# A change to a kernel

A Trainium2 kernel in Tile. Each change is traced through the code before it is run; then its result is given, and at the end why.

## The inputs

The reference program's inputs, by name, type and shape:

~~~text
x: float32 [4, 512, 128, 64]
L0_conv_ln_attn_g: float32 [8192]
L0_conv_ln_attn_b: float32 [8192]
L0_conv_ln_freq_g: float32 [8192]
L0_conv_ln_freq_b: float32 [8192]
L0_conv_ln_time_g: float32 [8192]
L0_conv_ln_time_b: float32 [8192]
L0_conv_Wk: float32 [8192, 64]
L0_conv_Wv: float32 [8192, 64]
L0_conv_Wr: float32 [8192, 64]
L0_conv_Wo: float32 [64, 8192]
L0_conv_w_decay: float32 [64]
L0_conv_freq_W: float32 [64, 64, 3]
L0_conv_freq_b: float32 [64]
L0_conv_time_W: float32 [8192, 1, 3]
L0_conv_time_b: float32 [8192]
L0_conv_time_ln_g: float32 [8192]
L0_conv_time_ln_b: float32 [8192]
L0_conv_ffn_W1: float32 [64, 256]
L0_conv_ffn_b1: float32 [256]
L0_conv_ffn_W2: float32 [256, 64]
L0_conv_ffn_b2: float32 [64]
L1_conv_w_real: float32 [64, 128, 128]
L1_conv_w_imag: float32 [64, 128, 128]
~~~

## The kernel

This version passes the check below. Parts that the changes do not touch are left out, as marked.

~~~python
from contextlib import ExitStack, nullcontext
import numpy as np
import concourse.bass as bass
import concourse.tile as tile
from concourse import mybir
from concourse.masks import make_identity
from concourse._compat import with_exitstack
F32 = mybir.dt.float32
AF = mybir.ActivationFunctionType
ALU = mybir.AluOpType
PSUM = bass.MemoryType.PSUM
DRAM = bass.MemoryType.DRAM
P = 128
T = 512
NF = 128
H = 64
D = NF * H
NCH = D // P
SL = 512
NS = D // SL
NPR = NCH // 2
NT = T // P
S = 64
FF = 4 * H
M = 128
KMA = 25
HALO = KMA // 2
TURN = 16
MODES = np.concatenate([np.arange(0, M, 4), np.arange(2, M, 4), np.arange(1, M, 2)])
HALVES = np.arange(D).reshape(-1, 2, 2, 2, H)
HALVES[:, 1] = HALVES[:, 1, :, ::-1].copy()
HALVES = HALVES.reshape(D)
EPS = 1e-5
# ... lines 34 to 60 left out
):
    B = x.shape[0]
    dram = ctx.enter_context(tc.tile_pool(name="dram", bufs=1, space=DRAM))
    x4 = [dram.tile([T, D], F32, tag=f"x4_{b}", name=f"x4_{b}") for b in range(B)]
    after = layer0(tc, dram, x, xt, vecs, wkvr, wo, wdec, wconv, fbias, w1, fb1, w2, fb2, x4)
    layer1(tc, x4, wri, dftv, dftu, dftd, dfte, idfte, idfto, avg, avgh, out, after)
@with_exitstack
def layer0(ctx, tc, dram, x, xt, vecs, wkvr, wo, wdec, wconv, fbias, w1, fb1, w2, fb2, x4):
    nc = tc.nc
    B = x.shape[0]
    x2d = [dram.tile([NCH, P, T], F32, tag=f"x2_{b}", name=f"x2_{b}") for b in range(B)]
    tod = [dram.tile([NCH, P, T], F32, tag=f"to_{b}", name=f"to_{b}") for b in range(B)]
    cgd = dram.tile([NCH, 2, P], F32, tag="cgd", name="cgd")
    decay = ctx.enter_context(tc.tile_pool(name="decay", bufs=1))
    fr = ctx.enter_context(tc.tile_pool(name="fr", bufs=3))
    wxp = ctx.enter_context(tc.tile_pool(name="wxp", bufs=2))
    const = ctx.enter_context(tc.tile_pool(name="const", bufs=1))
    bk = ctx.enter_context(tc.tile_pool(name="bk", bufs=2))
    rowp = ctx.enter_context(tc.tile_pool(name="rowp", bufs=1))
    tiny = ctx.enter_context(tc.tile_pool(name="tiny", bufs=2))
    ps_a = ctx.enter_context(tc.tile_pool(name="ps_a", bufs=1, space=PSUM))
    ps_c = ctx.enter_context(tc.tile_pool(name="ps_c", bufs=1, space=PSUM))
    ps_s = ctx.enter_context(tc.tile_pool(name="ps_s", bufs=1, space=PSUM))
    ps_m = ctx.enter_context(tc.tile_pool(name="ps_m", bufs=1, space=PSUM))
    ps_p = ctx.enter_context(tc.tile_pool(name="ps_p", bufs=1, space=PSUM))
    def two(pool, tag):
        return pool.tile([P, 2, SL], F32, tag=tag, name=tag)
    ident = const.tile([P, P], F32, name="ident")
    make_identity(nc, ident)
    mhalf = const.tile([P, NT], F32, name="mhalf")
    nc.gpsimd.memset(mhalf, -0.5)
    ones = const.tile([P, 32], F32, name="ones")
    nc.gpsimd.memset(ones, 1.0)
    pick = const.tile([P, 2], F32, name="pick")
# ... lines 95 to 97 left out
    onesd = const.tile([P, 1], F32, name="onesd")
    nc.gpsimd.memset(onesd, 1.0 / D)
    def load(name, src):
        t = const.tile(list(src.shape), F32, name=name)
        nc.scalar.dma_start(t, src)
        return t
# ... lines 104 to 111 left out
    sel = fr.tile([P, 2, 2, S], F32, name="sel", bufs=1)
    for k in range(2):
        for i in range(2):
            nc.vector.tensor_copy(sel[:, k, i, :], ident[:, k * S : (k + 1) * S])
    nc.scalar.activation(dec, dec, AF.Exp)
    nc.scalar.activation(dec, dec, AF.Exp, scale=-1.0)
    decb = decay.tile([P, T + 2 * P], F32, name="decb")[:, 0:T]
    nc.vector.tensor_copy(decb, dec.to_broadcast([P, T]))
    cgs = [fr.tile([P, P], F32, name=f"cg{k}", bufs=1) for k in range(3)]
    for cg in cgs:
        nc.gpsimd.memset(cg, 0.0)
    at_one = const.tile([P, 2], F32, name="at_one")
    nc.vector.tensor_reduce(at_one[:, 0:1], ident.rearrange("p (q k) -> p q k", k=32)[:, :, 1], mybir.AxisListType.X, ALU.add)
    nc.vector.tensor_scalar(at_one[:, 1:2], at_one[:, 0:1], -1.0, 1.0, ALU.mult, ALU.add)
    cbias = const.tile([P, NCH], F32, name="cbias")
    tb_all = vec[:, TB, :]
    fix = vec[:, G3 : B3 + 1, :].rearrange("p k c -> p c k")
    AHEAD = 14
    halves = [slice(0, H), slice(H, P)]
    def neighbours(q, c):
        return (c - 1, q), (c + 1, 1 - q)
    def rows_of(q, d):
        return 1 - q if d < 0 else q
    def prepare():
        both = rowp.tile([P, SL], F32, tag="rg", name="both")[:, 0:P].rearrange("p (k c) -> p k c", k=2)
        pcs = two(ps_c, "c"), two(ps_m, "m")
        for k, v in ((0, G2), (1, B2)):
            for r in range(2):
                for q in range(2):
# ... lines 141 to 143 left out
                    nc.tensor.matmul(
                        o[:, at], lhsT=wc_sb[:, q, 0:P], rhs=src[:, at], start=q == 0, stop=True,
                        skip_group_check=True,
                    )
                for q in range(2):
                    j = r if q == 0 else 1 - r
                    for d, n in neighbours(q, 0):
                        first, last = 2 * q + j, 2 * q + j + NCH - 4
                        first, last = first + 4 * (first + d < 0), last - 4 * (last + d >= NCH)
                        qn = (first + d) // 2 % 2
                        rs = halves[rows_of(qn, d)]
                        nc.tensor.matmul(
                            pcs[r][halves[n], k, first : last + 1 : 4], lhsT=wc_sb[rs, qn, P:],
                            rhs=vec[rs, v, first + d : last + d + 1 : 4], start=False, stop=True,
                            skip_group_check=True,
                        )
        for r in range(2):
# ... lines 161 to 165 left out
        pg = two(ps_c, "c")
        nc.tensor.transpose(pg[:, 0, 0:P], both.rearrange("p k c -> p (k c)"), ident)
        cgt = rowp.tile([P, SL], F32, tag="state", name="cgt")[:, 0:P]
        nc.vector.tensor_copy(cgt, pg[:, 0, 0:P])
        for k in range(2):
            nc.scalar.dma_start(cgd[:, k, :], cgt[k * NCH : (k + 1) * NCH, :])
        t012 = rowp.tile([P, SL], F32, tag="rg", name="t012")[:, 0 : 3 * NCH].rearrange("p (k c) -> p k c", k=3)
# ... lines 173 to 183 left out
    sums = {}
    def rsqrt(rs, var):
        nc.gpsimd.tensor_scalar(rs, var, EPS, None, ALU.add)
        nc.gpsimd.tensor_tensor(rs, rs, mhalf, ALU.pow)
    def cols(name):
        return tiny.tile([P, NT], F32, tag=name, name=name)
    def spread(ps, col):
        for t in range(NT):
            nc.tensor.matmul(
                ps[:, t * P : (t + 1) * P], lhsT=col[:, t : t + 1].to_broadcast([P, P]), rhs=ident,
                start=True, stop=True,
            )
    def add_up(st, i, pair, squares, first, last):
        for j in range(2):
            for k, src in ((0, pair), (1, squares)):
                q = 2 * j + k
                nc.tensor.matmul(
                    st[32 * q : 32 * q + 32, :], lhsT=ones, rhs=src[:, j, :],
                    start=first, stop=last,
                )
    def finish(st, bank, tag):
        s_sb = rowp.tile([P, SL], F32, tag="s", name="s_sb")
        nc.scalar.copy(s_sb, st)
        yield CHAIN
        pm = bank()
# ... lines 209 to 213 left out
        me = tiny.tile([P, NT, 2], F32, tag=f"me{tag}", name="me")
        nc.vector.tensor_copy(me.rearrange("p t k -> p (t k)"), pm[:, 0 : 2 * NT])
        return me[:, :, 0], me[:, :, 1]
    def moments(mean, square, tag):
        var, rs, mrs = cols(f"var{tag}"), cols(f"rs{tag}"), cols(f"mrs{tag}")
        nc.vector.tensor_tensor(var, mean, mean, ALU.mult)
        nc.vector.tensor_tensor(var, square, var, ALU.subtract)
        rsqrt(rs, var)
        nc.vector.tensor_tensor(mrs, mean, rs, ALU.mult)
        return rs, mrs
    def rows(bank, a, b, names):
        both = rowp.tile([P, 2, SL], F32, tag=names, name=names)
        for k, col in enumerate((a, b)):
            pb = bank()
            spread(pb, col)
            nc.scalar.copy(both[:, k, :], pb)
            yield CHAIN
        return both[:, 0, :], both[:, 1, :]
    def pair_of(row):
        return row.unsqueeze(1).to_broadcast([P, 2, SL])
    def load_x(b, i):
        xp = fr.tile([P, 2, SL], F32, tag="xp", name="xp")
        nc.sync.dma_start(xp, xt[b, 2 * i : 2 * i + 2].rearrange("c p t -> p c t"))
        return xp
    def spare(tag, n):
        if tag in ("wk", "wx"):
            return wxp.tile([P, 2, n], F32, tag=tag, name=tag, bufs=2 if tag == "wk" else 3)
        return fr.tile([P, 2, n], F32, tag=tag, name=tag, bufs=4 if tag == "z" else 3)
    def c_bank():
        return two(ps_c, "c")
    def of_a():
        return two(ps_a, "a")[:, 0, :]
    def of_p():
        return ps_p.tile([P, SL], F32, tag="p", name="p")
    projected = {}
    scanned = {}
    carried = {}
    causal = {}
    scale = {}
    opened = {}
    ahead = {}
    begin = {}
    free_s = [True]
    feeding = [False]
    held = [False]
    narrowly = set()
    last_fetch = [None]
    after = {"sync": []}
    def project(b):
        pa = two(ps_m, "m") if b == 1 else two(ps_a, "a")
        held[0] = b == 1
        if b == 0:
            psum_w = ps_p.tile([P, SL], F32, tag="p", name="psum_w")
        stt = rowp.tile([P, NT, NS, 6], F32, tag="stt", name="stt")
        def token_major(i, xk):
            s, h = i // 2, i % 2 * 2
            nc.sync.dma_start(
                xk, x[b, h * P : (h + 2) * P, s * SL : (s + 1) * SL].rearrange("(t p) d -> p t d", p=P)
            )
            return xk
        def statistics(i, xk):
            s, h = i // 2, i % 2 * 2
            for t in range(2):
                stats = nc.vector.bn_stats(stt[:, h + t, s, :], xk[:, t, :])
                if b > 1:
                    tc.keep_in_program_order(stats)
        def weights(i):
            if i < NPR:
                w = spare("wx", SL).rearrange("p k n -> p (k n)").rearrange("p (c s) -> p c s", c=4)
                nc.sync.dma_start(w, wkvr[2 * i : 2 * i + 4, :, 0 : 4 * S].rearrange("c p s -> p c s"))
                for k in range(2):
                    ws[i + k] = w[:, 2 * k : 2 * k + 2, :]
        def scale_weights(i, wq, pinned=False):
            for j in range(2):
                w = wq[:, j, 0 : 3 * S]
                scaled = nc.vector.tensor_scalar_mul(w, w, vec[:, G1, 2 * i + j : 2 * i + j + 1])
                if pinned:
                    tc.keep_in_program_order(scaled)
        ws, xps, xks = {}, {}, {}
        if b > 1:
            weights(0)
            with tc.issue_after(begin[project]):
                for k in range(2):
                    scale_weights(k, ws[k])
            xps[0] = load_x(b, 0)
        for i in range(NPR):
            first, last = i == 0, i == NPR - 1
            if b > 1:
                xks[i] = token_major(i, two(bk, "sq" if i % 2 else "x2"))
                if i % 2 == 0:
                    weights(i + 2)
                if not last:
                    xps[i + 1] = load_x(b, i + 1)
                wq, xp = ws.pop(i), xps.pop(i)
                for k in (i - 2, NPR - 2, NPR - 1) if last else (i - 2,):
                    if k in xks:
                        statistics(k, xks.pop(k))
            else:
                if b == 0:
                    wq, xk = two(fr, "x1")[:, :, 0 : 4 * S + 3], spare("z", SL)
                else:
                    wq, xk = spare("wk", 4 * S), spare("wx", SL)
                n = 4 * S + 2 * (b == 0)
                nc.sync.dma_start(wq[:, :, 0 : n], wkvr[2 * i : 2 * i + 2, :, 0 : n].rearrange("c p s -> p c s"))
                xp = load_x(b, i)
                xks[i] = token_major(i, xk)
                for k in (i - b, NPR - 1) if last else (i - b,):
                    if k in xks:
                        statistics(k, xks.pop(k))
            if b == 0:
                nc.gpsimd.memset(wq[:, :, n:], 1.0)
                for j in range(2):
                    c = 2 * i + j
                    w = wq[:, j, :]
                    nc.tensor.matmul(
                        psum_w[0 : S + 2, 0 : 4 * S + 3], lhsT=w[:, 3 * S : 4 * S + 2], rhs=w,
                        start=c == 0, stop=c == NCH - 1,
                    )
            if b < 2:
                scale_weights(i, wq)
            for j in range(2):
                for k in range(2):
                    nc.tensor.matmul(
                        pa[:, k, :], lhsT=wq[:, j, k * P : (k + 1) * P], rhs=xp[:, j, :],
                        start=first and j == 0, stop=last and j == 1,
                    )
                if b > 1 and j == 1 and i + 2 < NPR:
                    scale_weights(i + 2, ws[i + 2], True)
                yield 1.0
        kvrg = rowp.tile([P, 2, SL], F32, tag="kvrg", name="kvrg")
        nc.scalar.copy(kvrg, pa)
        held[0] = False
        projected[b] = (kvrg, stt, psum_w) if b == 0 else (kvrg, stt)
    def scan(b):
        kvrg, stt, *left = projected.pop(b)
        bank = of_p if b == 1 else of_a
        rs, sq = cols("rs1"), cols("sq1")
        mean = cols("mean1")
        var = cols("var1")
        mv = tiny.tile([P, NT, 2], F32, tag="mv", name="mv")
        for t in range(NT):
            nc.vector.bn_aggr(mv[:, t, :], stt[:, t, :, :])
        nc.vector.tensor_copy(mean, mv[:, :, 0])
        nc.vector.tensor_tensor(sq, mean, mean, ALU.mult)
        nc.vector.tensor_tensor(sq, sq, mv[:, :, 1], ALU.add)
        nc.vector.tensor_copy(var, mv[:, :, 1])
        rsqrt(rs, var)
        if b == 0:
            psum_w, = left
            w_sb = rowp.tile([P, SL], F32, tag="rg", name="w_sb")
            nc.vector.tensor_copy(w_sb[0 : S + 2, 0 : 4 * S + 3], psum_w[0 : S + 2, 0 : 4 * S + 3])
            twice = rowp.tile([P, SL], F32, tag="state", name="twice")
            t4 = twice[S : S + 2, 0 : 6 * S].rearrange("p (q i s) -> p q i s", i=2, s=S)
            for i in range(2):
                nc.vector.tensor_copy(t4[:, :, i, :], w_sb[S : S + 2, 0 : 3 * S].rearrange("p (q s) -> p q s", s=S))
            pw = bank()
            for q in range(3):
                nc.tensor.matmul(
                    pw[:, 2 * q : 2 * q + 2], lhsT=twice[S : S + 2, 2 * S * q : 2 * S * (q + 1)],
                    rhs=ident[S : S + 2, S : S + 2], start=True, stop=True,
                )
            pq = pw[:, P : P + S + 3]
            nc.tensor.matmul(
                pq, lhsT=sel[0:S, 0, :, :].rearrange("p i s -> p (i s)"), rhs=w_sb[0:S, 3 * S : 4 * S + 3],
                start=True, stop=True,
            )
            gw = sums["gw"] = const.tile([P, 3], F32, name="gw")
            bw = sums["bw"] = const.tile([P, 3], F32, name="bw")
            pw3 = pw[:, 0:6].rearrange("p (q k) -> p q k", k=2)
            nc.vector.tensor_scalar_mul(gw, pw3[:, :, 0], -1.0)
            nc.vector.tensor_copy(bw, pw3[:, :, 1])
            qo = sums["qo"] = const.tile([P, S + 1], F32, name="qo")
            nc.vector.tensor_copy(qo[S:P, 0:S], pq[S:P, 0:S])
            nc.vector.tensor_scalar_mul(qo[S:P, S:], pq[S:P, S + 2 :], 1.0 / D)
        gw, bw, qo = sums["gw"], sums["bw"], sums["qo"]
        rb, mb = yield from rows(bank, rs, mean, "rm" if b > 1 else "rm3")
        if b == 0:
            kv = two(fr, "x1")
        else:
            kv = spare("wx", SL)
        for k in range(2):
            pk = bank()
            nc.tensor.matmul(
                pk, lhsT=sel[:, k, :, :].rearrange("p i s -> p (i s)"), rhs=kvrg[:, 0, :],
                start=True, stop=True,
            )
            nc.vector.scalar_tensor_tensor(kv[:, k, :], mb, gw[:, k : k + 1], pk, ALU.mult, ALU.add)
            nc.vector.tensor_tensor(kv[:, k, :], kv[:, k, :], rb, ALU.mult)
            yield CHAIN
        pr = bank()
        nc.tensor.matmul(
            pr, lhsT=sel[0:S, 0, :, :].rearrange("p i s -> p (i s)"), rhs=kvrg[0:S, 1, :],
            start=True, stop=True,
        )
        rg = rowp.tile([P, SL], F32, tag="rg", name="rg")
        nc.vector.scalar_tensor_tensor(rg, mb, gw[:, 2:3], pr, ALU.mult, ALU.add)
        nc.vector.tensor_tensor(rg, rg, rb, ALU.mult)
        nc.scalar.activation(rg, rg, AF.Sigmoid, bias=bw[:, 2:3])
        nc.vector.tensor_scalar(kv[:, 1, :], kv[:, 1, :], bw[:, 1:2], None, ALU.add)
        nc.vector.scalar_tensor_tensor(kv[:, 0, :], kv[:, 0, :], bw[:, 0:1], kv[:, 1, :], ALU.add, ALU.mult)
        state = rowp.tile([P, SL], F32, tag="state", name="state")
        nc.vector.tensor_tensor_scan(state, decb, kv[:, 0, :], 0.0, ALU.mult, ALU.add)
        rst = rowp.tile([P, SL], F32, tag="rst", name="rst", bufs=2)
        nc.vector.tensor_tensor(rst, rg, state, ALU.mult)
        yield CHAIN
        pq = bank()
        nc.tensor.matmul(pq[S:P, :], lhsT=qo[S:P, 0:S], rhs=rst[S:P, :], start=True, stop=True)
        hs = rowp.tile([P, SL], F32, tag="rg", name="hs")
        nc.vector.scalar_tensor_tensor(hs[S:P, :], kvrg[S:P, 1, :], 2.0, pq[S:P, :], ALU.mult, ALU.add)
        nc.vector.tensor_tensor(hs[S:P, :], hs[S:P, :], rst[S:P, :], ALU.mult)
        yield CHAIN
        pe = bank()
        for t in range(NT):
            tt = slice(t * P, (t + 1) * P)
            nc.tensor.matmul(pe[:, t : t + 1], lhsT=rst[S:P, tt], rhs=qo[S:P, S:], start=True, stop=True)
            nc.tensor.matmul(pe[:, NT + t : NT + t + 1], lhsT=hs[S:P, tt], rhs=onesd[S:P, :], start=True, stop=True)
        mean2 = cols("mean2")
        nc.vector.tensor_tensor(mean2, pe[:, 0:NT], mean, ALU.add)
        nc.vector.tensor_tensor(sq, pe[:, NT : 2 * NT], sq, ALU.add)
        rs, mrs = moments(mean2, sq, 2)
        scanned[b] = rst, rs, mrs
        yield CHAIN
    def attend_and_convolve(b):
        rst, rs, mrs = scanned.pop(b)
        rb, mb = yield from rows(of_a, rs, mrs, "rm4" if b == 1 else "rm")
        whole = b == 0
        if not whole:
            nc.vector.tensor_scalar(mb, mb, at_one[:, 1:2], at_one[:, 0:1], ALU.mult, ALU.add)
        x1s, zs, ws, waiting = {}, {}, {}, {}
        def attend(i):
            xp = load_x(b, i)
            wo_sb = fr.tile([P, P], F32, tag="wo", name="wo_sb")
            nc.sync.dma_start(wo_sb, wo[:, i, :])
            at = two(ps_a, "a")
            for j in range(2):
                for hs in halves:
                    nc.tensor.matmul(
                        at[hs, j, :], lhsT=wo_sb[halves[j], hs], rhs=rst[halves[j], :], start=True, stop=True
                    )
            x1 = x1s[i] = fr.tile([P, 2, SL], F32, tag="x1", name="x1")
            nc.vector.tensor_tensor(x1, at, xp, ALU.add)
            z = fr.tile([P, 2, SL], F32, tag="z", name="z", bufs=4)
            for j in range(2):
                zs[2 * i + j] = z[:, j, :]
            nc.vector.tensor_tensor(z, x1, pair_of(rb), ALU.mult)
            if whole:
                nc.vector.tensor_tensor(z, z, pair_of(mb), ALU.subtract)
        def scaled(i):
            for j in range(2 * (not whole)):
                at = H * (j ^ i % 2)
                nc.sync.dma_start(cgs[i % 3][at : at + 2, :], cgd[2 * i + j])
            wcs = fr.tile([P, 2, P + H], F32, tag="wcs", name="wcs")
            for j in range(2):
                c = 2 * i + j
                ws[c] = wcs[:, j, :]
                nc.scalar.mul(wcs[:, j, :], wc_sb[:, i % 2, :], vec[:, G2, c : c + 1])
        def convolve(i):
            cv = c_bank() if i % 2 or held[0] else two(ps_m, "m")
            for j in range(2 * (not whole)):
                rs = halves[j ^ i % 2]
                for hs in halves:
                    nc.tensor.matmul(
                        cv[hs, j, :], lhsT=cgs[i % 3][rs, hs], rhs=mb[rs, :], start=True, stop=False
                    )
            def own(start):
                for j in range(2):
                    c = 2 * i + j
                    nc.tensor.matmul(cv[:, j, :], lhsT=ws[c][:, 0:P], rhs=zs[c], start=start, stop=True, skip_group_check=whole)
            edge = whole and i in (0, NPR - 1)
            if edge:
                own(True)
            for j in range(2):
                c = 2 * i + j
                for n, h in neighbours(i % 2, c):
                    if 0 <= n < NCH:
                        rs = halves[rows_of(n // 2 % 2, n - c)]
                        nc.tensor.matmul(
                            cv[halves[h], j, :], lhsT=ws[n][rs, P:], rhs=zs[n][rs, :],
                            start=whole and not edge, stop=whole, skip_group_check=whole,
                        )
            if not edge:
                own(False)
            if whole:
                for j in range(2):
                    c = slice(2 * i + j, 2 * i + j + 1)
                    nc.scalar.activation(cv[:, j, :], cv[:, j, :], AF.Gelu_apprx_tanh, bias=cbias[:, c])
            else:
                nc.scalar.activation(cv, cv, AF.Gelu_apprx_tanh)
            x2 = two(bk, "x2")
            whole_x2 = nc.vector.tensor_tensor(x2, cv, x1s.pop(i), ALU.add)
            if i == NPR - 2:
                begin[project] = whole_x2.ins
            nc.gpsimd.dma_start(x2d[b][2 * i : 2 * i + 2].rearrange("c p t -> p c t"), x2)
            sq2 = bk.tile([P, 2, SL], F32, tag="sq", name="sq2")
            nc.scalar.activation(sq2, x2, AF.Square)
            for c in (2 * i - 2, 2 * i - 1):
                zs.pop(c, None)
                ws.pop(c, None)
            if i + 2 < NPR:
                scaled(i + 2)
            waiting[i] = x2, sq2
        for i in range(NPR + 3):
            while begin[attend_and_convolve] < b + (min(i, 3) - 3) / 4:
                yield BLOCKED
            if i < 2:
                scaled(i)
            if i < NPR:
                attend(i)
                yield 1.0
            if 1 < i < NPR + 2:
                convolve(i - 2)
                yield 5.0
            while i == 3 and feeding[0]:
                yield BLOCKED
            if i == 3:
                st = ps_s.tile([P, SL], F32, tag="s", name="st")
                free_s[0] = False
            if i > 2:
                add_up(st, i - 3, *waiting.pop(i - 3), i == 3, i == NPR + 2)
                yield 1.0
            if b == 0 and i >= NPR and i < NPR + 2:
                begin[attend_and_convolve] = b + (0.25 if i == NPR else 0.75)
        begin[attend_and_convolve], free_s[0] = b + 1, True
        mean3, sq3 = yield from finish(st, of_a, 3)
        carried[b] = moments(mean3, sq3, 3)
    def fetch(tag, src, b, i):
        t = bk.tile([P, 2, SL], F32, tag=tag, name=tag, bufs=3 if tag == "kx" else 2)
        last_fetch[0] = nc.sync.dma_start(t, src[b][2 * i : 2 * i + 2].rearrange("c p t -> p c t"))
        return t
    def normed(b, i, x2, xr, rb, mb, pinned=False):
        nc.sync.dma_start(x2, x2d[b][2 * i : 2 * i + 2].rearrange("c p t -> p c t"))
        first = nc.vector.tensor_tensor(xr, x2, pair_of(rb), ALU.mult)
        if pinned:
            tc.keep_in_program_order(first)
        nc.vector.tensor_tensor(xr, xr, pair_of(mb), ALU.subtract)
    def tapped(b, i, xr, to, pinned=False):
        for j in range(2):
            c = slice(2 * i + j, 2 * i + j + 1)
            nc.scalar.activation(
                to[:, j, :], xr[:, j, :], AF.Identity, bias=tb_all[:, c], scale=vec[:, W2, c]
            )
            for k, w in ((1, W1), (2, W0)):
                tap = nc.vector.scalar_tensor_tensor(
                    to[:, j, k:], xr[:, j, : SL - k], vec[:, w, c], to[:, j, k:], ALU.mult, ALU.add
                )
                if pinned and j == 0 and k == 1:
                    tc.keep_in_program_order(tap)
        cc = slice(2 * i, 2 * i + 2)
        nc.gpsimd.tensor_tensor(to[:, :, 0:2], to[:, :, 0:2], fix[:, cc, :], ALU.add)
        nc.gpsimd.dma_start(tod[b][cc].rearrange("c p t -> p c t"), to)
    def convolve_ahead(b, bank):
        rb, mb = yield from rows(bank, *carried[b], "rm3")
        ahead[b] = rb, mb
        for i in range(AHEAD):
            xr = spare("x1", SL)
            normed(b, i, xr, xr, rb, mb, True)
            yield
            tapped(b, i, xr, spare("z", SL), True)
            yield
    def convolve_time(b):
        bank = of_a if b == B - 1 else of_p
        made = AHEAD if b in ahead else 0
        moment = carried.pop(b)
        if made:
            rb, mb = ahead.pop(b)
        else:
            rb, mb = yield from rows(bank, *moment, "rm" if b == B - 1 else "rm3")
        st = bank()
        waiting, added = [], 0
        n = NPR - made
        for k in range(n + 2):
            while waiting and waiting[0][0] == k - 2:
                add_up(st, 0, *waiting.pop(0)[1:], added == 0, added == NPR - 1)
                added += 1
            if k < n:
                if b == B - 1:
                    x2, xr, to, sq = spare("xp", SL), spare("x1", SL), spare("z", SL), two(bk, "sq")
                else:
                    x2 = bk.tile([P, 2, SL], F32, tag="kx", name="x2", bufs=3)
                    xr, to = two(bk, "kd"), bk.tile([P, 2, SL], F32, tag="k3", name="to", bufs=3)
                    sq = bk.tile([P, 2, SL], F32, tag="sq4", name="sq4", bufs=2)
                normed(b, made + k, x2, xr, rb, mb, made > 0 and k < 4)
                tapped(b, made + k, xr, to)
                nc.scalar.activation(sq, to, AF.Square)
                waiting.append((k, to, sq))
                i = k * made // n
                if i != (k + 1) * made // n:
                    to = fetch("kh", tod, b, i)
                    sq = bk.tile([P, 2, SL], F32, tag="mid", name="sq5", bufs=4)
                    nc.scalar.activation(sq, to, AF.Square)
                    waiting.append((k, to, sq))
            yield 7.0 * (NPR + 2) / (n + 2)
        mean, sq = yield from finish(st, bank, 4)
        causal[b] = moments(mean, sq, 4)
        if b == B - 1:
            yield CHAIN
    def residual(b, i):
        rb, mb = scale[b]
        x2 = fetch("kx", x2d, b, i)
        to = fetch("kh", tod, b, i)
        d = two(bk, "kd")
        nc.vector.tensor_tensor(d, to, pair_of(rb), ALU.mult)
        nc.vector.tensor_tensor(d, d, pair_of(mb), ALU.subtract)
        return x2, d
    def add_residual(b, i, x2, d):
        x3 = spare("z", SL) if b == B - 1 and i < 2 else bk.tile([P, 2, SL], F32, tag="k3", name="x3", bufs=3)
        for j in range(2):
            c = slice(2 * i + j, 2 * i + j + 1)
            tc.keep_in_program_order(nc.scalar.activation(
                d[:, j, :], d[:, j, :], AF.Identity, bias=vec[:, B4, c], scale=vec[:, G4, c]
            ))
        nc.vector.tensor_tensor(x3, d, x2, ALU.add)
        return x3
    def open_feed(b):
        last = b == B - 1
        scale[b] = yield from rows(of_a if last else of_p, *causal.pop(b), "rm3" if last else "rm4")
        opened[b] = {}
        for i in range(2):
            opened[b][i] = add_residual(b, i, *residual(b, i))
            yield CHAIN
    def feed_forward(b):
        x3s = opened.pop(b)
        mids, x4s, obs, sums2 = {}, {}, {}, {}
        lag = 1 if b + 2 < B else 2
        turn = [0]
        while not free_s[0]:
            yield BLOCKED
        feeding[0] = True
        def unit():
            turn[0] ^= 1
            return two(ps_m, "m") if turn[0] else c_bank()
        def widen(i, q):
            x3 = x3s[i]
            pm = unit()
            for h in range(2):
                for j in range(2):
                    nc.tensor.matmul(
                        pm[halves[j], h, :], lhsT=w1_sb[halves[h], q * H : (q + 1) * H], rhs=x3[halves[h], j, :],
                        start=True, stop=True,
                    )
            mid = mids[i, q] = bk.tile([P, 2, SL], F32, tag="mid", name="mid", bufs=4)
# ... lines 655 to 657 left out
        def narrow(i, q):
            if q == 0:
                sums2[i] = of_p(), ps_s.tile([P, SL], F32, tag="s", name="pb")
            mid = mids.pop((i, q))
            for h in range(2):
                for j in range(2):
                    nc.tensor.matmul(
                        sums2[i][j][halves[h], :], lhsT=w2_sb[halves[j], q, :], rhs=mid[halves[j], h, :],
                        start=q == 0, stop=q == 3,
                    )
# ... lines 668 to 673 left out
            else:
                x4s[i] = [bk.tile([P, SL], F32, tag="x4t", name="x4t", bufs=3) for _ in range(2)]
            for j, pa in enumerate(sums2.pop(i)):
                summed = nc.vector.scalar_tensor_tensor(x4s[i][j], pa, fb2_sb, x3[:, j, :], ALU.add, ALU.add)
            if i == NPR - 3:
                after["vector"] = summed.ins
        def store(i):
            pt = unit()
            for j, x4t in enumerate(x4s.pop(i)):
                for t in range(NT):
                    nc.tensor.transpose(pt[:, j, t * P : (t + 1) * P], x4t[:, t * P : (t + 1) * P], ident)
            s = i // 2
            if i % 2 == 0:
                obs[s] = bk.tile([P, NT, SL], F32, tag="ob", name="ob")
            o = obs[s][:, :, i % 2 * 2 * P : (i % 2 + 1) * 2 * P].rearrange("p t (j w) -> p j t w", j=2)
            pt = pt.rearrange("p j (t w) -> p j t w", t=NT)
            if i % 2:
                for h in range(2):
                    nc.scalar.copy(o[:, :, :, halves[1 - h]], pt[:, :, :, halves[h]])
                nc.gpsimd.dma_start(
                    x4[b][:, s * SL : (s + 1) * SL].rearrange("(t p) d -> p t d", p=P), obs.pop(s)
                )
            else:
                nc.scalar.copy(o, pt)
        early = None
        done = 0.0
# ... lines 700 to 702 left out
        for i in range(NPR + lag):
            if i >= lag:
                store(i - lag)
            for q in range(4):
                done += quarter
                if i < NPR:
                    if q < 2:
                        widen(i, q + 2)
                    elif i + 1 < NPR:
                        widen(i + 1, q - 2)
                    if i + 2 < NPR and q == 1:
                        coming = residual(b, i + 2)
                        if b == B - 1 and i % 4 == 2:
                            after["sync"].append(last_fetch[0].ins)
                    if i + 2 < NPR and q == 3:
                        x3s[i + 2] = add_residual(b, i + 2, *coming)
                    narrow(i, q)
                if q == 3 and b + 2 < B and i > 1:
                    early = early or convolve_ahead(b + 1, lambda: unit()[:, 0, :])
                    next(early, None)
                if q == 3 or narrowly:
                    yield done
                    done = 0.0
        feeding[0] = False
    CHAIN = 6.0
    BLOCKED = -1.0
    def run(b, stages):
        for stage, share in stages:
            for weight in stage(b):
                if weight == CHAIN or stage is attend_and_convolve:
                    narrowly.add((stage, b))
                elif weight != BLOCKED:
                    narrowly.discard((stage, b))
                yield BLOCKED if weight == BLOCKED else weight * share / whole[stage]
            narrowly.discard((stage, b))
    def in_turn(leads, *pairs):
        at, running = [0.0, 0.0], [None, None]
        def step(k):
            n = int(at[k])
            b, *stages = pairs[n][k]
            if running[k] is None:
                first = stages[0][0]
                if first in needed and b not in needed[first]:
                    return False
                running[k] = run(b, stages)
            share = next(running[k], None)
            if share == BLOCKED:
                return False
            if share is None:
                running[k] = None
# ... lines 753 to 756 left out
        while min(at) < len(pairs):
            n = int(at[0])
            lead = leads[n] + (leads[n + 1] - leads[n]) * (at[0] - n) if n < len(pairs) else 0.0
            k = 1 if at[1] < at[0] + lead else 0
            if at[k] >= len(pairs) or not step(k):
                step(1 - k)
    def nothing(b):
        yield 1.0
    J, Z, A, C, O, F = project, scan, attend_and_convolve, convolve_time, open_feed, feed_forward
# ... lines 766 to 788 left out
def layer1(ctx, tc, x4, wri, dftv, dftu, dftd, dfte, idfte, idfto, avg, avgh, out, after):
    nc = tc.nc
    B = len(x4)
    CG = 4
    G = 2
    dft = ctx.enter_context(tc.tile_pool(name="dft", bufs=1))
    slabs = ctx.enter_context(tc.tile_pool(name="slabs", bufs=2))
    io = ctx.enter_context(tc.tile_pool(name="io", bufs=2))
    const = ctx.enter_context(tc.tile_pool(name="const1", bufs=1))
    spec = ctx.enter_context(tc.tile_pool(name="spec", bufs=1))
    ps = ctx.enter_context(tc.tile_pool(name="ps", bufs=4, space=PSUM))
    def load(pool, eng, name, src):
        t = pool.tile(list(src.shape), F32, name=name)
        eng.dma_start(t, src)
        return t
# ... lines 804 to 811 left out
    NG = H // CG
    NP = G * NS // 2
    def pair():
        return ps.tile([P, 2, SL], F32, tag="a", name="a", bufs=2)
    def bank():
        return ps.tile([P, SL], F32, tag="b", name="b", bufs=4)
    def by_c(row):
        return row.rearrange("p (a c l) -> p a l c", c=H, l=2)
    def by_n(row):
        return row.rearrange("p (a l c) -> p a l c", c=H, l=2)
    def by_f(row):
        return row.rearrange("p (a l c) -> p c a l", c=H, l=2)
    def slab(b, s):
        xin = slabs.tile([P, NT, SL], F32, tag="big", name="xin", bufs=5)
        nc.sync.dma_start(
            xin, x4[b][:, s * SL : (s + 1) * SL].rearrange("(c p) d -> p c d", p=P)
        )
        return xin
    def shifted_blocks(b, g, i):
        xin = slabs.tile([P, 2, 2 * SL], F32, tag="big", name="xin", bufs=5)
        c = slice(g * 2 * SL, (g + 1) * 2 * SL)
        later = x4[b][P - TURN : T - TURN, c].rearrange("(c p) d -> p c d", p=P)
        if i == 0:
            nc.sync.dma_start(xin[TURN:P, 0, :], x4[b][0 : P - TURN, c])
            nc.sync.dma_start(xin[0:TURN, 0, :], x4[b][T - TURN : T, c])
            nc.sync.dma_start(xin[:, 1, :], later[:, 1, :])
        else:
            nc.sync.dma_start(xin, later[:, 0:3:2, :])
        return xin
    def behind(b, n, ins):
        return tc.issue_after(ins) if b == 0 and n < 5 else nullcontext()
    def butterflies(b0, n):
        b, g = divmod(n, NS // 2)
        b += b0
        edge = io.tile([P, SL], F32, tag="edge", name="edge")
        us, vs, ts = [], [], []
        made = None
        two = 1 if g == NS // 4 else 2
# ... lines 850 to 854 left out
        for i, xin in enumerate(xins):
            at = 2 * g + i
            if i == 0:
                sides = [xin[0 : 2 * TURN, 0, k * SL : (k + 1) * SL] for k in range(2)]
                with behind(b, at, after["scalar"]):
                    for k, q in ((0, 32), (1, H), (1, H + 32)):
                        nc.scalar.copy(edge[q : q + 2 * TURN, :], sides[k])
            v = slabs.tile([P, 2, SL], F32, tag="uv1", name="v")
            u = io.tile([P, 2, SL], F32, tag="uv0", name="u")
# ... lines 864 to 870 left out
        for op in (ALU.add, ALU.subtract):
            t = io.tile([P, 2, SL], F32, tag="ev", name="ev")
# ... lines 873 to 877 left out
    def products(b0, n, xf, two, edge, first, us, vs, ts):
# ... lines 879 to 883 left out
        for i in range(2):
            for k in range(2):
                for r in range(2):
                    h = 1 - r
                    nc.tensor.matmul(
                        pf[k][r][h * H : (h + 1) * H, :], lhsT=dftd_sb[:, i, r, :], rhs=vs[i][:, k, :],
                        start=(i == 0), stop=False,
                    )
        for i in range(2 * (2 - two)):
            for r in range(2):
                nc.tensor.matmul(
                    pf[1][r][r * H : (r + 1) * H, :], lhsT=dftu_sb[:, i, r, :], rhs=us[i][:, 1, :],
                    start=(i == 0), stop=False,
                )
        for k in range(two):
            for i in range(2):
                for r in range(2):
                    q = r * H + i * H // 2
                    nc.tensor.matmul(
                        pf[k][r][q : q + H // 2, :], lhsT=dftv_sb[:, i, r, :], rhs=ts[i][:, k, :],
                        start=True, stop=False,
                    )
        for k in range(2):
            for r in range(2):
                at = slice(k * H + 32 * r, k * H + 32 * r + 2 * TURN)
                for h in range(2):
                    hs = slice(h * H, (h + 1) * H)
                    nc.tensor.matmul(
                        pf[k][r][hs, :], lhsT=dfte_sb[at, hs], rhs=edge[at, :] if k + r else first,
                        start=False, stop=True,
                    )
        for k in range(2):
            s = 2 * g + k
            slab_of = xf[:, :, :, b, 4 * s : 4 * s + 4]
            copy = nc.vector.tensor_copy if k == 1 and n == NP - 1 else nc.scalar.copy
            copy(slab_of[:, 0], by_f(pf[k][0]))
            for h in range(2):
                rows, turned = slice(h * H, (h + 1) * H), slice((1 - h) * H, (2 - h) * H)
                copy(slab_of[rows, 1], by_f(pf[k][1][turned]))
    def transform(b0, xf, pair0):
        for n in range(NP):
            *_, made = pair0 if n == 0 else butterflies(b0, n)
            products(b0, n, xf, *made)
        return made[-1][1]
    def mix(xf, last):
        N = G * NF
# ... lines 930 to 932 left out
        def fetch_weights(g):
            w = ws[g] = slabs.tile([P, 4, CG, M], F32, tag="big", name="w", bufs=5)
            nc.sync.dma_start(w[:, 0:2], wri[:, g])
            return w
        def load_weights(g):
            w = fetch_weights(g)
            nc.gpsimd.tensor_tensor(w[:, 2], w[:, 0], w[:, 1], ALU.subtract)
            nc.gpsimd.tensor_tensor(w[:, 3], w[:, 0], w[:, 1], ALU.add)
        def differ(g):
            d = ds[g] = slabs.tile([P, CG, N], F32, tag="uv1", name="d")
            c = slice(CG * g, CG * g + CG)
            nc.vector.tensor_tensor(d, xc[:, 0, c], xc[:, 1, c], ALU.subtract)
        def common(g):
# ... lines 946 to 951 left out
            first = io.tile([P, 2, SL], F32, tag="uv0", name="first")
            other = io.tile([P, 2, SL], F32, tag="ev", name="other")
            for at in range(4):
                nc.scalar.copy(first[at * q : (at + 1) * q], pk[at // 2 * q : (at // 2 + 1) * q])
            nc.scalar.copy(other[0:H], pk[H:P])
            turns[g] = pk, (first, other)
        def whole(g, k, terms, y, c):
            for i, parts in enumerate(terms):
                for at, (r, of, m) in enumerate(parts[k]):
                    nc.tensor.matmul(
                        y[at * q : (at + 1) * q, c % 2 * N : (c % 2 + 1) * N],
                        lhsT=ws[g][:, of, c, m * q : (m + 1) * q], rhs=xc[:, r, CG * g + c, :],
                        start=i == 0, stop=i + 1 == len(terms),
                    )
        quads = (((0, 0), (1, 0), (0, 1), (1, 1)), ((0, 2), (0, 3), (1, 2), (1, 3)))
        def own(g):
            terms = [[[(r, 2 + r, m) for r, m in part] for part in quads]]
            py = pys[g] = [[bank(), bank()] for _ in range(2)]
            for k in range(2):
                for c in range(CG):
                    whole(g, k, terms, py[k][c // 2], c)
        def alone(g):
            terms = [[[(0, r, m) for r, m in part] for part in quads], [[(1, 2 - 2 * r, m) for r, m in part] for part in quads]]
            py = [[bank(), bank()] for _ in range(2)]
            for k in range(2):
                for c in range(CG):
                    whole(g, k, terms, py[k][c // 2], c)
            for k in range(2):
                for j in range(2):
                    nc.scalar.copy(
                        xc[:, k, CG * g + 2 * j : CG * g + 2 * j + 2].rearrange("p c n -> p (c n)"), py[k][j]
                    )
        def second_turn(g):
            pk, (_, other) = turns[g]
            turned[g] = nc.vector.tensor_copy(other[H:P], pk[H:P])
        def join(g, ks=(0, 1)):
            for k in ks:
                turn = turns[g][1][k]
                for j in range(2):
                    y = xc[:, k, CG * g + 2 * j : CG * g + 2 * j + 2].rearrange("p c n -> p (c n)")
                    joined[g] = nc.vector.tensor_tensor(y, pys[g][k][j], turn[:, j, :], ALU.add)
        w = fetch_weights(0)
        nc.gpsimd.tensor_scalar(w[:, 2], w[:, 1], -1.0, 0.0, ALU.mult, ALU.add)
        gate = io.tile([1, 1], F32, tag="gate", name="gate", bufs=1)
# ... lines 996 to 1024 left out
    def invert(b0, xf, ahead):
        halves, blocks = {}, {}
        def even_waves(n):
            evs = pair()
            for h in range(2):
                hs = slice(h * H, (h + 1) * H)
                nc.tensor.matmul(evs[:, h, :], lhsT=idfte_sb[hs, :], rhs=slab_of(n)[hs, 0], start=True, stop=True)
            return evs
        def slab_of(n):
            b, s = divmod(n, NS)
            return xf[:, :, :, b, 4 * s : 4 * s + 4].rearrange("p r c a l -> p r a c l")
        def odd_waves(n):
            ods = pair()
            for i in range(2):
                nc.tensor.matmul(ods[:, i, :], lhsT=idfto_sb[:, i, :], rhs=slab_of(n)[:, 1], start=True, stop=True)
            return ods
        def join(n, evs, ods):
            even = io.tile([P, 2, SL], F32, tag="ev", name="even")
            two = io.tile([P, SL], F32, tag="even", name="two")
            nc.scalar.copy(two, evs[:, 1, :])
            halves[n] = []
            for i, op in enumerate((ALU.add, ALU.subtract)):
                nc.vector.tensor_tensor(even[:, i, :], evs[:, 0, :], two, op)
            for i in range(2):
                pm = (slabs if i else io).tile([P, 2, SL], F32, tag=f"uv{i}", name="pm")
                for k, op in enumerate((ALU.add, ALU.subtract)):
                    nc.vector.tensor_tensor(pm[:, k, :], even[:, i, :], ods[:, i, :], op)
                halves[n].append(pm)
        def fetch(n):
            b, s = divmod(n, NS)
            c = slice(s * SL, (s + 1) * SL)
            xin = slab(b0 + b, s)
            halo = io.tile([P, SL], F32, tag="edge", name="halo")
# ... lines 1058 to 1065 left out
        def within(n, js):
            xin, _, po = blocks[n]
            if n == G * NS - 1:
                po += [whole[:, k, :] for whole in (pair(), pair()) for k in range(2)]
            for j in js:
                if n < G * NS - 1:
                    po.append(bank())
                nc.tensor.matmul(po[j], lhsT=avg_sb[:, j, :], rhs=xin[:, j, :], start=True, stop=False)
        def across(n):
            b, s = divmod(n, NS)
            xin, halo, po = blocks.pop(n)
            for j in range(NT):
                at = slice(32 * j, 32 * j + (HALO if j in (0, NT - 1) else 2 * HALO))
                nc.tensor.matmul(po[j], lhsT=avgh_sb[at, :], rhs=halo[at, :], start=False, stop=True)
            pm = halves.pop(n)
            begun = None
            for j in (1, 3, 0, 2):
                with tc.issue_after(begun.ins) if begun else nullcontext():
                    nc.vector.tensor_tensor(by_n(xin[:, j, :]), by_n(po[j]), by_c(pm[j % 2][:, j // 2, :]), ALU.add)
                if j == 3 and n == G * NS - 1:
                    begun = next(ahead)
            nc.gpsimd.dma_start(
# ... lines 1088 to 1105 left out
    with tc.manual_schedule(engines={nc.tensor.engine}):
        ahead = butterflies(0, 0)
        for b0 in range(0, B, G):
            xf = spec.tile([P, 2, H, G, NF // 2, 2], F32, tag="xf", name="xf")
# ... lines 1110 to 1126 left out
    at = np.concatenate([np.arange(T - TURN, T), np.arange(TURN)])
# ... lines 1128 to 1136 left out
    tiles = [slice(i * P, (i + 1) * P) for i in range(NT)]
# ... lines 1138 to 1140 left out
        at = [t for t in range(s.start - HALO, s.start) if t >= 0]
# ... lines 1142 to 1155 left out
    def cols(v):
        return v[HALVES].reshape(NCH, P).T
# ... lines 1158 to 1190 left out
def kernel(**inputs):
# ... lines 1192 to 1195 left out
    arrays = _inputs(x, given)
    nc = _bacc.Bacc("TRN2", target_bir_lowering=False, num_devices=1)
    args = [nc.dram_tensor(f"in_{n}", v.shape, F32, kind="ExternalInput").ap() for n, v in arrays.items()]
    args.append(nc.dram_tensor("out_0", (x.shape[0], T, D), F32, kind="ExternalOutput").ap())
# ... lines 1200 to 1204 left out
~~~

## The check

Each version is built for the chip and then run in the instruction-level simulator with its race detector on. The run must end, and the outputs must be finite and agree with the reference within bounds. A version can fail by a data race, a semaphore race, a deadlock, NaN or inf, wrong values, a read of memory that it has not written, or a refusal by the build. The simulator fills memory that was never written with NaN and refuses most reads of bytes that still belong to an earlier tile. Tile gives a tile its slot at its first write; tiles of one tag take their slots in the order in which the code first writes them, while other ready work may be reordered; a deadlock over slots is found when the kernel is built.

## Change 1, to the kernel above

~~~diff
--- before.py
+++ after.py
@@ -445,13 +445,20 @@
             wo_sb = fr.tile([P, P], F32, tag="wo", name="wo_sb")
             nc.sync.dma_start(wo_sb, wo[:, i, :])
             at = two(ps_a, "a")
+            summed = b == 1 and i % 3 == 1
             for j in range(2):
                 for hs in halves:
                     nc.tensor.matmul(
-                        at[hs, j, :], lhsT=wo_sb[halves[j], hs], rhs=rst[halves[j], :], start=True, stop=True
+                        at[hs, j, :], lhsT=wo_sb[halves[j], hs], rhs=rst[halves[j], :], start=True, stop=not summed
                     )
             x1 = x1s[i] = fr.tile([P, 2, SL], F32, tag="x1", name="x1")
-            nc.vector.tensor_tensor(x1, at, xp, ALU.add)
+            if summed:
+                for j in range(2):
+                    for hs in halves:
+                        nc.tensor.matmul(at[hs, j, :], lhsT=ident[hs, hs], rhs=xp[hs, j, :], start=False, stop=True)
+                nc.scalar.copy(x1, at)
+            else:
+                nc.vector.tensor_tensor(x1, at, xp, ALU.add)
             z = fr.tile([P, 2, SL], F32, tag="z", name="z", bufs=4)
             for j in range(2):
                 zs[2 * i + j] = z[:, j, :]
~~~

### Trace

1. Hunks, in order.
   - `summed = b == 1 and i % 3 == 1` picks the trips.
   - The four `wo` matmuls into `at` (pool `ps_a`, tag "a", 2 banks) get `stop=not summed`.
   - When `summed`, four matmuls with `ident[hs, hs]` and `xp[hs, j, :]` go into `at[hs, j, :]` with `start=False`, and `nc.scalar.copy(x1, at)` replaces the vector add. Other trips keep the add. No tag, shape or buffer count changes.

2. Trips. `NPR` is 64 / 2 = 32, so for b = 1 i runs 0 to 31: i = 0 is the old path, i = 1 the new one, i = 16 new, i = 31 new (31 % 3 = 1). Batches 0, 2 and later never take it.

3. Are the shapes and operands legal? `ident[0:64, 0:64]` is K = 64, M = 64, and `ident[64:128, 64:128]` likewise. `xp[hs, j, :]` is 64 × 512 on the same partitions. Each output is 512 fp32, one 2 KiB bank. `ident` is filled by `make_identity` before any use, and `xp` by `load_x`. All of it is fp32. Legal.

4. Is the sum right? Product: `ident[hs, hs].T @ xp[hs, j]` is `xp[hs, j]`, landing on partitions `hs` of bank j. In bank 0 the first matmul clears quadrants 0 and 1, and the second clears quadrants 2 and 3. Their bits are then set over all 512 columns. Bank 1 goes the same way. The identity matmuls have `start=False`, so they add. If the writes come one after another, `at` holds wo·rst + x, the old value.

5. ScalarE copy: reading 2 × 512 fp32 of PSUM into SBUF is legal. It is a cross-engine read, so Tile places a wait on the last TensorE write. The slot of `at` is released after that copy, and that of `xp` after the identity matmuls. `z` reads `x1` on VectorE after a wait on ScalarE. No slot is held longer by a later instruction, so no cycle appears.

6. Do all TensorE writes of one bank stay in order? The row tile comes from the SBUF start partition of the operands, the column tile from the output's. For i = 1:
   - W00: rows 0, columns 0, bank 0
   - W01: rows 0, columns 64, bank 0
   - W10: rows 64, columns 0, bank 1
   - W11: rows 64, columns 64, bank 1
   - I00: rows 0, columns 0, bank 0
   - I01: rows 64, columns 64, bank 0
   - I10: rows 0, columns 0, bank 1
   - I11: rows 64, columns 64, bank 1

   Before the change, `lhsT=wo_sb[halves[j], hs]` tied bank j to row tile j. Now bank 0 gets W01 from row tile 0 and I01 from row tile 64 at partitions 64 to 127. Bank 1 gets W10 from row tile 64 and I10 from row tile 0 at partitions 0 to 63. All are 64 × 64 tiles, one tiling mode.

7. Does something order W01 before I01? The Trainium skill's page on PSUM says that different row tiles may not access one bank at the same time, that software must synchronise them, and that two such writes in one bank × quadrant raise the collision error. Both are TensorE instructions, and Tile gives a pair on that engine queue order only, which does not cover row tiles. The TensorE page says matmuls start and finish in program order, but also that tiles in different row groups overlap, starting about 4 ns apart. In-order completion is thus no separation. Between I00 (rows 0) and I01 (rows 64), adjacent and both in bank 0, there is no wait either. A wait for `xp`'s DMA before I00 waits on a DMA, not on W01.

8. Does other printed code mix row tiles in a bank this way? `widen` writes bank h from `halves[h]`, and `narrow` writes bank j from `halves[j]`. `convolve` uses `halves[j ^ i % 2]` for the `cgs` products. For its neighbours, with q = i % 2, `rows_of` gives q for j = 0 on both sides and 1 - q for j = 1: again one half per bank. `own` uses all 128 rows. In `scan`, `pw` takes K = 2 from partition 64 and then K = 64 from partition 0, which are tiles of different height, so it is not the same mode. The new group is the first printed one where same-size tiles of both halves meet in a bank.

9. Weighing. Arithmetic, initialisation, slots and legality close. What stays open is unordered TensorE writes from two row tiles into one bank, including the same quadrants, at every `summed` trip and first at b = 1, i = 1. Serial execution would give correct values, so the race report should come first. The forecast is a PSUM bank conflict between row tiles.

Verdict before the run: it fails with a data race (chance of passing: 12 in 100).

### Result

The version failed with a data race.

~~~text
PsumBankConflict: PSUM bank conflict (core 0): PE WRITE(a_2553) and the earlier PE WRITE(a_2553) both use PSUM bank 0, partitions 64-95, and nothing orders them: the earlier instruction is PE instruction #857 and engine PE is only synchronized with PE instructions through #847. PSUM collision: two Tensor Engine matmuls from different row tiles (stationary operands at SBUF partitions 0 and 64, tiling mode 64x64) write the same PSUM bank quadrant (partitions 64-127 and 64-127) without ordering. The PE array runs different row tiles of one tiling mode concurrently; on trn2 this is NRT error 1004 (PSUM_COLLISION) at 4 or more fp32 columns per matmul and silently wrong sums at 1-2 columns.
Prior Instruction I-2555 :  PE Matmult out=[dt.float32@a_2553_set+65536:[[1024, 64], [1, 512]]] in=[dt.float32@rst_2306_set:[[512, 64], [1, 512]], dt.float32@wo_sb_2551_set+64:[[128, 64], [1, 64]]] start_tensor_calc=True stop_tensor_calc=False tile_size=(64, 64) tile_position=(0, 64) 
Current Instruction I-2560 :  PE Matmult out=[dt.float32@a_2553_set+65536:[[1024, 64], [1, 512]]] in=[dt.float32@xp_2549_set+65536:[[1024, 64], [1, 512]], dt.float32@ident_106_set+8256:[[128, 64], [1, 64]]] start_tensor_calc=False stop_tensor_calc=True tile_size=(64, 64) tile_position=(64, 64) 
~~~

## Trying a fix

Steps 6 and 7 found it: prior I-2555 is W01 (tile_position (0, 64), stop_tensor_calc=False), current I-2560 is I01 (tile_position (64, 64)), both in bank 0, and PE is synchronized only through #847. An addition of x spanning all rows keeps it on TensorE.

~~~diff
--- before.py
+++ after.py
@@ -455,6 +455,5 @@
             if summed:
                 for j in range(2):
-                    for hs in halves:
-                        nc.tensor.matmul(at[hs, j, :], lhsT=ident[hs, hs], rhs=xp[hs, j, :], start=False, stop=True)
+                    nc.tensor.matmul(at[:, j, :], lhsT=ident, rhs=xp[:, j, :], start=False, stop=True)
                 nc.scalar.copy(x1, at)
             else:
~~~

Each bank now gets 64-row tiles of one half, then one matmul over 128 rows: the passing pattern of convolve, where cgs products precede own(False). Both wo writes set the bits of all quadrants, so x is added once; the zeros of ident contribute nothing from finite xp. No tile or slot is added. What remains is a fault hidden behind the first, such as the order around the ScalarE copy; that risk looks small. Chance of passing: 90 in 100.

The patched version passed the check.

The pass confirms that the patched version orders its TensorE writes for the checker and keeps the values within bounds; it was not run on a chip. The patch cures the fault: the matmul with `lhsT=ident` spans all rows, so no two 64x64 tiles of different rows meet in a bank. The residual stays on TensorE and the ScalarE copy stays, so no part of the change is given up. The printed code shows no other place to mend.

## Why change 1 failed

The rule is on the Trainium skill's PSUM page: different row tiles of one tiling mode may not write the same bank and quadrant unordered. Queue order on TensorE does not supply that order. Before the change, `lhsT=wo_sb[halves[j], hs]` kept bank j on row tile j, and x was added on VectorE after a wait. After the change, bank 0 takes W01 from row tile 0 and I01 from row tile 64 at partitions 64 to 127, and bank 1 has the mirrored pair, W10 and I10, at partitions 0 to 63.

A chip can be harmed by such writes where they overlap in time: the page measured error 1004 for them at 4 or more fp32 columns. This kernel itself was not run on a chip.

The trace in hindsight. The forecast of the trace was right. Step 6 decided it by listing W01 against I01, exactly the reported pair, and step 7 then denied that queue order separates row tiles. Recounted: `NPR` = 32, and i = 1, 16 and 31 all satisfy `i % 3 == 1`. Step 7's extra pair, I00 and I01, writes different quadrants; the message does not report it, and its status stays open. Step 8 passes over `prepare`, whose printed neighbour matmuls also work out to one half per `pcs[r]`. The failing run settles that program order on PE does not satisfy the checker here. The pass of the patched version shows that 64x64 tiles of one half followed by a 128-row matmul in the same bank do satisfy it, as in `convolve`.

To carry over. When a matmul is added to an existing PSUM accumulation, list the SBUF start partition, tile size and output quadrant of every matmul in that bank; two row tiles of one tiling mode must not meet in a bank and quadrant unordered. An operand sliced by output half, such as `ident[hs, hs]`, can break a bank-to-row-tile pairing that the old operands kept.
